# Conditioned feed-forward with expert low-rank second layer, by seven-product block multiplication

A Trainium2 kernel in raw Bass, and a series of changes to it. Each change is traced through the code, then its result is given.

Batches are taken in pairs, and each pair's four input quadrants G11, G22, G12 and G21 go through seven block products in place of eight, first for the conditioned layer and then, after a router has made gates, for a second layer with low-rank expert terms. Every operand of these products is split in two: the scalar engine, or GpSimd for some weights, writes a rounded high part (`act_hi`, `w_hi`), the vector engine writes the remainder (`act_lo`, `w_lo`), and the tensor engine accumulates products in PSUM banks. The combinations `t1` to `t4` are formed partly in place in `src` and partly in `buf3`, and finished quadrants are gathered in `buf1`, `buf2` and `buf3` before they are stored. Each engine's queue is written by hand. Semaphores with running counts, such as `hi_done`, `lo_done` and `bank_done` numbered by `op_no` and `group_no`, order dependent work between queues and within a queue.

## The inputs

The reference program's inputs, by name, type and shape:

~~~text
x: float32 [16, 512, 1024]
cond_1024: float32 [16, 512]
L0_cond_W3: float32 [512, 1024]
L0_cond_b3: float32 [1024]
L0_cond_W2: float32 [1024, 1024]
L0_cond_b2: float32 [1024]
L0_ffn_W_base: float32 [1024, 1024]
L0_ffn_b_base: float32 [1024]
L0_ffn_A_s: float32 [1024, 16]
L0_ffn_B_s: float32 [16, 1024]
L0_ffn_A_r: float32 [6, 1024, 16]
L0_ffn_B_r: float32 [6, 16, 1024]
L0_ffn_W_router: float32 [1024, 6]
L0_ffn_b_router: float32 [6]
~~~

## The kernel

This version passes the check below. Parts that the changes do not touch are left out, as marked.

~~~python
from contextlib import ExitStack
import concourse.bass as bass
from concourse import mybir
F32 = mybir.dt.float32
F32R = mybir.dt.float32r
ALU = mybir.AluOpType
ACT = mybir.ActivationFunctionType
AX = mybir.AxisListType
P = 128
NPROD = 7
H = 4
G11, G22, G12, G21 = range(4)
ONTO = (2, 3, 4, 6)
BATCH_OF = {G11: 0, G21: 0, G12: 1, G22: 1}
HALF_OF = {G11: 0, G21: 1, G12: 0, G22: 1}
C11, C12, C22, C21 = range(4)
GB, GA = range(2)
Q11, Q12, Q21, Q22 = range(4)
def adaln_ffn(nc, xT, condT, w3, b3, w2, b2, wbase, bbase, acat, bcat, brouter, outT, E, R):
    NB, K, _, T = xT.shape
    NP = NB // 2
    D = K * P
    QK = condT.shape[1]
    AC = P
    assert E + (E + 1) * R <= AC
    TT = T // P
    HALF = K // 2
    OPS = NPROD * H
    LAST = NP - 1
    ALL = 2 * NP
    y_dram = nc.dram_tensor("y_scratch", (NB, K, P, T), F32, kind="Internal").ap()
    hw_dram = nc.dram_tensor("hw_scratch", (NB, AC, T), F32, kind="Internal").ap()
    logits_dram = nc.dram_tensor("logits_scratch", (NB, E, T), F32, kind="Internal").ap()
    gates_dram = nc.dram_tensor("gates_scratch", (NB, E, T), F32, kind="Internal").ap()
    with ExitStack() as ctx:
        def sb(name, shape, dt=F32, stack=ctx):
            return stack.enter_context(nc.sbuf_tensor(name, shape, dt))
        def sem(name):
            return ctx.enter_context(nc.semaphore(name))
# ... lines 40 to 121 left out
        ps = ctx.enter_context(nc.psum_tensor("ps", [P, 8, T], F32))
        Z_BANK = 4
        H_BANK = {GA: 6, GB: 7}
        Q_BANK, QT_BANK, WARM_BANK = 4, 6, 0
# ... lines 126 to 133 left out
        q_turned = sem("q_turned")
        q_biased = sem("q_biased")
        q_ready = sem("q_ready")
        first_hi_done = sem("first_hi_done")
        w2_hi_done = sem("w2_hi_done")
        s4_hi_done = sem("s4_hi_done")
        s3_hi_done = sem("s3_hi_done")
        a22_hi_done = sem("a22_hi_done")
        w2_lo_done = sem("w2_lo_done")
        s2_hi_done = sem("s2_hi_done")
        s1_hi_done = sem("s1_hi_done")
        s1_made = sem("s1_made")
        s2_made = sem("s2_made")
        s4_made = sem("s4_made")
        s3_made = sem("s3_made")
        const_step = sem("const_step")
        grow_set = sem("grow_set")
        x_loaded = [sem(f"x_loaded{t}") for t in range(4 * H)]
        first_sum = sem("first_sum")
        first_mean = sem("first_mean")
        first_x1 = sem("first_x1")
        x_scaled = {q: sem(f"x_scaled{q}") for q in (G11, G22, G21)}
        shift_made = [sem(f"shift_made{q}") for q in ("a1", "b2", "t1", "a2")]
        shift2_made = sem("shift2_made")
        t1_made = sem("t1_made")
        t2_made = sem("t2_made")
        t3_made = sem("t3_made")
        t4_made = sem("t4_made")
        hi_done = sem("hi_done")
# ... lines 163 to 216 left out
        def slot(g, n, k):
            return H * ((g + n) % 2) + k
        def op_no(g, n, k):
            return OPS * g + H * n + k + 1
        def used_no(g, n, k):
            return (H - 1) * (NPROD * g + n) + k + 1
        def group_no(g, n, j):
            return OPS * g + H * n + j + 1
        def four(g, j):
            return H * g + j + 1
        def scaled_no(i, q, k):
            return H * (i - (q == G11)) + k + 1
        def y_no(i, c, j):
            return 4 * H * i + H * c + j + 1
        def gate_no(i, w):
            return 2 * i + w + 1
        def loads(g, q, n=0):
            if g < NP:
                return 16 * (g + 1)
            return 16 * (NP + {G11: 1, G21: 1, G12: 3, G22: 2}[q] * (g - NP) + n + 1)
        tile = lambda q, k: H * q + k
        STEPS = 10
        WB_ORDER = (0, 1, 3, 2, 4, 5, 6)
# ... lines 240 to 242 left out
        def _(sp):
            def load_x(i, q, k):
                sp.dma_start(src[:, tile(q, k), :], xT[2 * i + BATCH_OF[q], H * HALF_OF[q] + k]
                             ).then_inc(x_loaded[tile(q, k)], 16)
# ... lines 247 to 257 left out
            def load_next(i, q, k):
                if i < LAST:
                    load_x(i + 1, q, k)
                else:
                    load_y(0, q, k)
            def load_w3(h):
                for k in range(QK):
                    sp.dma_start(w3_raw[:, h, k], w3[h, k]).then_inc(w3_loaded[h * QK + k], 16)
            def load_w2(q, raw, k):
                sp.dma_start(raw[:, k, :], w2[q // 2, H * (q % 2) + k]).then_inc(w2_loaded[H * min(q, Q21) + k], 16)
            def load_quadrant(out, q, done):
                first = K * (q // 2) + H * (q % 2)
                sp.dma_start(out, wbase[first:first + H].rearrange("k p w -> p k w")).then_inc(done, 16)
            def store_logits(i, w):
                sp.wait_ge(h_copied, gate_no(i, w))
                sp.dma_start(logits_dram[2 * i + (w == GB)], h_sb[w][0:E, :]).then_inc(logits_stored, 16)
# ... lines 274 to 280 left out
            def store_gates(i, w):
                sp.wait_ge(gates_ready, gate_no(i, w))
                sp.dma_start(gates_dram[2 * i + (w == GB)].rearrange("e (p t) -> p e t", t=TT), wtok[:]
                             ).then_inc(gates_stored, 16)
            def load_grow(i, w):
                n = gate_no(i, w)
                sp.wait_ge(gates_stored, 16 * n)
                if n > 1:
                    sp.wait_ge(hw_ready, n - 1)
                else:
                    sp.wait_ge(grow_set, 2)
                for e in range(E):
                    sp.dma_start(grow[E + e * R:E + (e + 1) * R, :],
                                 gates_dram[2 * i + (w == GB), e].partition_broadcast(R)).then_inc(grow_loaded, 16)
            def store_hw(i, w):
                sp.wait_ge(hw_ready, gate_no(i, w))
                sp.dma_start(hw_dram[2 * i + (w == GB)], h_sb[w][:]).then_inc(hw_stored[w], 16)
# ... lines 298 to 318 left out
            def store_c11(i, j):
                sp.wait_ge(relu_done, four(i, j))
                sp.dma_start(y_dram[2 * i, j], buf1[:, j, :]).then_inc(buf1_stored[j], 16)
            def pair(i):
# ... lines 323 to 331 left out
                    if i > 0:
                        if j == 0:
                            store_logits(i - 1, GA)
                        elif j == 1:
                            load_logits(i - 1, GA)
                        elif j == 2:
                            store_gates(i - 1, GB)
                if last:
                    load_quadrant(wl_raw[:, 1], Q12, wl_loaded[1])
                for k in range(H if i > 0 else 0):
                    sp.wait_ge(lo_done, op_no(i, 3, k))
                    load_next(i, G12, k)
                    if k == 1:
                        load_grow(i - 1, GB)
                if last:
                    sp.wait_ge(bank_done, group_no(i, 2, H - 1))
                    load_quadrant(wl_raw[:, 2], Q21, wl_loaded[2])
                    load_quadrant(wh_raw[:, 2], Q22, wh_loaded[2])
                for k in range(H):
                    sp.wait_ge(lo_done, op_no(i, 4, k))
                    load_next(i, G22, k)
                if i > 0:
# ... lines 354 to 358 left out
                for k in range(H):
                    sp.wait_ge(lo_done, op_no(i, 5, k))
                    load_next(i, G11, k)
                    if k == 0 and i > 0:
# ... lines 363 to 371 left out
                    load_quadrant(wl_raw[:, 4], Q12, wl_loaded[4])
                for k in range(H):
                    sp.wait_ge(lo_done, op_no(i, 6, k))
                    load_next(i, G21, k)
                    if k == 0 and i > 0:
                        store_hw(i - 1, GA)
                    if k > 0:
                        sp.wait_ge(c22_done, four(i, k - 1))
                        sp.dma_start(y_dram[2 * i + 1, H + k - 1], buf3[:, k - 1, :]).then_inc(buf3_stored[k - 1], 16)
                        if i == 0:
                            load_next(0, G12, k - 1)
                sp.wait_ge(c22_done, four(i, H - 1))
                sp.dma_start(y_dram[2 * i + 1, K - 1], buf3[:, H - 1, :]).then_inc(buf3_stored[H - 1], 16)
                if i == 0:
                    load_next(0, G12, H - 1)
                if last:
                    sp.wait_ge(bank_done, group_no(i, 5, H - 1))
                    load_quadrant(wl_raw[:, 5], Q11, wl_loaded[5])
                    load_quadrant(wh_raw[:, 5], Q21, wh_loaded[5])
                for j in range(H):
                    sp.wait_ge(c21_done, four(i, j))
                    sp.dma_start(y_dram[2 * i, H + j], buf2[:, j, :]).then_inc(buf2_stored[j], 16)
            for i in range(NP):
                pair(i)
# ... lines 396 to 415 left out
            def pair2(p):
# ... lines 417 to 432 left out
                for k in range(H):
                    sp.wait_ge(lo_done, op_no(g, 3, k))
                    sp.dma_start(src[:, tile(G12, k), :], xT[2 * p, k]).then_inc(x_loaded[tile(G12, k)], 16)
                    if k == 1 and p == 0:
                        store_gates(LAST, GB)
# ... lines 438 to 441 left out
                for k in range(H):
                    sp.wait_ge(lo_done, op_no(g, 4, k))
                    sp.dma_start(src[:, tile(G22, k), :], xT[2 * p, H + k]).then_inc(x_loaded[tile(G22, k)], 16)
                for j in range(H):
                    sp.wait_ge(c11_out, four(p, j))
                    sp.dma_start(outT[2 * p, j], buf1[:, j, :]).then_inc(buf1_stored[j], 16)
                    sp.dma_start(src[:, tile(G12, j), :], xT[2 * p + 1, H + j]).then_inc(x_loaded[tile(G12, j)], 16)
                for j in range(H):
                    sp.wait_ge(buf1_stored[j], 16 * (2 * g + 1))
# ... lines 451 to 514 left out
            def w2_high(n, raw, k):
                nc.gpsimd.tensor_copy(w_hi[:, n, k, :], raw[:, k, :]).then_inc(w2_hi_done, 1)
# ... lines 517 to 533 left out
        def _(act):
# ... lines 535 to 547 left out
            def high(g, n, k, first=False):
                func, source, shifted = ACT.Copy, src, False
                if n == 2:
                    source, t = buf3, k
                else:
                    q = {0: G11, 1: G21, 3: G12, 4: G22, 5: G11, 6: G21}[n]
                    t = tile(q, k)
                if n == 2:
                    act.wait_ge(t2_made, four(g, k))
                elif n == 5:
                    act.wait_ge(t3_made, four(g, k))
                elif n == 6:
                    act.wait_ge(t4_made, four(g, k))
                elif g < NP:
                    act.wait_ge(shift_made[q], four(g - (n == 0), k))
                    shifted = True
                elif n == 3:
                    act.wait_ge(t1_made, four(g, k))
                else:
                    act.wait_ge(x_loaded[t], loads(g, q))
                    func = ACT.Copy if n == 0 else ACT.Relu
                if not first:
                    free(g, n, k)
                if shifted:
                    nc.scalar.activation(act_hi[:, slot(g, n, k), :], source[:, t, :], ACT.Identity,
                                         bias=shift[:, t:t + 1]).then_inc(hi_done, 1)
                else:
                    nc.scalar.activation(act_hi[:, slot(g, n, k), :], source[:, t, :], func).then_inc(hi_done, 1)
            def y_high(i, c, j):
                func = ACT.Copy
                if c == C11:
                    act.wait_ge(relu_done, four(i, j))
                elif c == C12:
                    act.wait_ge(c12_done, four(i, j))
                elif c == C22:
                    act.wait_ge(c22_done, four(i, j))
                    func = ACT.Relu
                else:
                    act.wait_ge(c21_done, four(i, j))
                    func = ACT.Relu
                if y_no(i, c, j) > 2:
                    act.wait_ge(y_used, y_no(i, c, j) - 2)
                else:
                    act.wait_ge(a_made, 1)
                buf = {C11: buf1, C12: buf1, C22: buf3, C21: buf2}[c]
                nc.scalar.activation(yhi[:, (y_no(i, c, j) - 1) % 2, :], buf[:, j, :], func).then_inc(yhi_done, 1)
            def copy_p0(g, j):
                act.wait_ge(bank_done, group_no(g, 0, j))
                if g > 0:
                    act.wait_ge(buf1_stored[j], 16 * 2 * g)
                if 0 < g <= NP:
                    act.wait_ge(y_used, y_no(g - 1, C12, j))
                nc.scalar.activation(buf1[:, j, :], ps[:, j, :], ACT.Copy).then_inc(p0_copied, 1)
            def copy_u2(g, j):
                act.wait_ge(bank_done, group_no(g, 2, j))
                if g > 0:
                    act.wait_ge(buf2_stored[j], 16 * g)
                if 0 < g <= NP:
                    act.wait_ge(y_used, y_no(g - 1, C21, j))
                nc.scalar.activation(buf2[:, j, :], ps[:, j, :], ACT.Copy).then_inc(u2_copied, 1)
            def copy_u4(g, j):
                act.wait_ge(bank_done, group_no(g, 3, j))
                if g == 0:
                    nc.scalar.activation(src[:, tile(G12, j), :], ps[:, j, :], ACT.Copy).then_inc(u4_copied, 1)
                    return
                act.wait_ge(t4_made, four(g, j))
                act.wait_ge(t3_made, four(g, j))
                act.wait_ge(lo_done, op_no(g, 2, j))
                nc.scalar.activation(buf3[:, j, :], ps[:, j, :], ACT.Copy).then_inc(u4_copied, 1)
            def relu(i, j):
                act.wait_ge(c11_done, four(i, j))
                nc.scalar.activation(buf1[:, j, :], buf1[:, j, :], ACT.Relu).then_inc(relu_done, 1)
            def c12(i, j):
                act.wait_ge(bank_done, group_no(i, 4, j))
                act.wait_ge(buf1_stored[j], 16 * (2 * i + 1))
                act.wait_ge(y_used, y_no(i, C11, j))
                nc.scalar.activation(buf1[:, j, :], ps[:, j, :], ACT.Relu, bias=b2_sb[:, j:j + 1]
                                     ).then_inc(c12_done, 1)
            def copy_h(i, w):
                act.wait_ge(y_used, y_no(i, C22 if w == GB else C21, H - 1))
                if i > 0:
                    act.wait_ge(hw_stored[w], 16 * i)
                nc.scalar.activation(h_sb[w][:], ps[0:AC, H_BANK[w], :], ACT.Copy).then_inc(h_copied, 1)
            def exponent(i, w):
                act.wait_ge(shift_ready, gate_no(i, w))
                nc.scalar.activation(ex[:], logits[:], ACT.Exp).then_inc(exp_done, 1)
            def first_hi(k):
                act.wait_ge(first_x1, k + 1)
                act.wait_ge(first_mean, k + 1)
                nc.scalar.activation(act_hi[:, slot(0, 0, k), :], src[:, tile(G11, k), :], ACT.Identity,
                                     bias=shift[:, tile(G11, k):tile(G11, k) + 1]).then_inc(hi_done, 1)
            def first_w2(k):
                act.wait_ge(w2_loaded[H * Q11 + k], 16)
                nc.scalar.activation(w_hi[:, 0, k, :], r11[:, k, :], ACT.Copy).then_inc(first_hi_done, 1)
            def first_total(k):
                t = tile(G11, k)
                act.wait_ge(x_loaded[t], 16)
                nc.scalar.activation(src[:, t, :], src[:, t, :], ACT.Copy,
                                     accum_out=vsum[:, t:t + 1]).then_inc(first_sum, 1)
            first_total(0)
            first_w2(0)
            first_hi(0)
            act.wait_ge(q_sum, 2)
            nc.scalar.activation(qrow[:, D // 2:D], ps[0:NB, Q_BANK + 1, :], ACT.Copy).then_inc(q_copied, 1)
            first_total(1)
            first_w2(1)
            first_total(2)
            first_hi(1)
            first_w2(2)
            first_total(3)
            first_hi(2)
            first_w2(3)
            x_scale(0, G21, 0)
            first_hi(3)
            for k in range(1, H):
                x_scale(0, G21, k)
                high(0, 1, k - 1, True)
            high(0, 1, H - 1, True)
            for k in range(H):
                x_scale(0, G22, k)
            for j in range(H):
                copy_p0(0, j)
            def sum_high(n, raw, k):
                act.wait_ge(s2_made if n == 2 else s1_made, k + 1)
                nc.scalar.activation(w_hi[:, n, k, :], raw[:, k, :], ACT.Copy
                                     ).then_inc(s2_hi_done if n == 2 else s1_hi_done, 1)
            sum_high(2, s2, 0)
            sum_high(2, s2, 1)
            high(0, 2, 0)
            sum_high(3, s12, 0)
            sum_high(2, s2, 2)
            high(0, 2, 1)
            sum_high(3, s12, 1)
            sum_high(2, s2, 3)
            high(0, 2, 2)
            sum_high(3, s12, 2)
            sum_high(3, s12, 3)
            high(0, 2, 3)
            for k in range(H):
                high(0, 3, k)
            act.wait_ge(a_loaded, 16)
            nc.scalar.activation(a_hi[:], a_raw[:], ACT.Copy).then_inc(a_hi_made, 1)
            act.wait_ge(bias_loaded, 16 * 4)
            def wb_high(n, k):
                if n == 3:
                    act.wait_ge(bank_done, group_no(LAST, 3, H - 1))
                    act.wait_ge(wb_s1, k + 1)
                elif n == 2:
                    act.wait_ge(wb_s2, k + 1)
# ... lines 697 to 702 left out
                nc.scalar.activation(w_hi[:, n, k, :], wl_raw[:, 2 if n == 3 else n, k, :], ACT.Copy
                                     ).then_inc(wb_hi_done, 1)
            def s3_high(k):
                act.wait_ge(s3_made, k + 1)
                nc.scalar.activation(w_hi[:, 5, k, :], r21[:, k, :], ACT.Copy).then_inc(s3_hi_done, 1)
            def pair(i):
                last = i == LAST
                if i > 0:
                    y_high(i - 1, C21, 0)
                    for j in range(H):
                        high(i, 1, j)
                        if j == 0:
                            copy_h(i - 1, GB)
                        else:
                            y_high(i - 1, C21, j)
                            copy_p0(i, j - 1)
                    copy_p0(i, H - 1)
                if i == 0:
                    for j in range(H):
                        copy_u2(0, j)
                    relu(0, 0)
                    relu(0, 1)
                    for k in range(H):
                        act.wait_ge(s4_made, k + 1)
                        act.wait_ge(w2_lo_done, 2 * H + k + 1)
                        nc.scalar.activation(w_hi[:, 4, k, :], r12[:, k, :], ACT.Copy).then_inc(s4_hi_done, 1)
                        high(0, 4, k)
                    for j in range(H):
                        copy_u4(0, j)
                    y_high(0, C11, 0)
                    relu(0, 2)
                    relu(0, 3)
                    y_high(0, C11, 1)
                    for k in range(H):
                        s3_high(k)
                    y_high(0, C11, 2)
                    high(0, 5, 0)
                    high(0, 5, 1)
                    c12(0, 0)
                    high(0, 5, 2)
                    high(0, 5, 3)
                    y_high(0, C11, 3)
                    c12(0, 1)
                    y_high(0, C12, 0)
                    c12(0, 2)
                    y_high(0, C12, 1)
                    c12(0, 3)
                    for k in range(H):
                        act.wait_ge(w2_lo_done, 4 * H + k + 1)
                        nc.scalar.activation(w_hi[:, 6, k, :], r22[:, k, :], ACT.Copy).then_inc(a22_hi_done, 1)
                    for k in range(H):
                        high(0, 6, k)
# ... lines 755 to 840 left out
            def lr_high_d(p):
                act.wait_ge(hd_made, p + 1)
                act.wait_ge(lr_done, four(p, H - 1))
                nc.scalar.activation(ha_hi[:], hd[:], ACT.Copy).then_inc(lr_hi_done, 1)
            def pair2(p):
# ... lines 846 to 863 left out
                if p == 0:
                    exponent(LAST, GB)
                    act.wait_ge(low_loaded, 16)
                    nc.scalar.activation(low_hi[:], low_raw[:], ACT.Copy).then_inc(low_hi_done, 1)
                lr_high_a(p)
                for j in range(H):
# ... lines 870 to 900 left out
        def _(dve):
            def condition(h):
                part = q1[:, h * HALF:(h + 1) * HALF, :]
                scaled = qn[:, h * HALF:(h + 1) * HALF, :]
                bias = b3_sb[:, h * HALF:(h + 1) * HALF].unsqueeze(2).to_broadcast([P, HALF, NB])
                dve.wait_ge(q_turned, h + 1)
                nc.vector.tensor_tensor(part, q_tok[h], bias, ALU.add).then_inc(q_biased, 1)
                dve.wait_ge(q_biased, 2 * h + 1)
                nc.vector.tensor_scalar(scaled, part, 0.0, float(T), ALU.max, ALU.mult).then_inc(q_biased, 1)
                nc.vector.tensor_scalar(part, part, 0.0, None, ALU.max).then_inc(q_ready, 1)
            def first_w2_low(k):
                dve.wait_ge(first_hi_done, k + 1)
                nc.vector.tensor_tensor(w_lo[:, 0, k, :], r11[:, k, :], w_hi[:, 0, k, :].bitcast(F32),
                                        ALU.subtract).then_inc(w2_lo_done, 1)
            def w2_low(n, raw, ks=range(H)):
                for k in ks:
                    if n == 4:
                        dve.wait_ge(s4_hi_done, k + 1)
                    elif n == 5:
                        dve.wait_ge(s3_hi_done, k + 1)
                    elif n == 6:
                        dve.wait_ge(a22_hi_done, k + 1)
                    elif n == 1:
                        dve.wait_ge(w2_hi_done, k + 1)
                    else:
                        dve.wait_ge(s2_hi_done if n == 2 else s1_hi_done, k + 1)
                    nc.vector.tensor_tensor(w_lo[:, n, k, :], raw[:, k, :], w_hi[:, n, k, :].bitcast(F32),
                                            ALU.subtract).then_inc(w2_lo_done, 1)
            def low(g, n, k):
                s = slot(g, n, k)
                if n == 2:
                    source = buf3[:, k, :]
                else:
                    t = tile({0: G11, 1: G21, 3: G12, 4: G22, 5: G11, 6: G21}[n], k)
                    source = src[:, t, :]
                dve.wait_ge(hi_done, op_no(g, n, k))
                if g < NP and n in (0, 1, 3, 4):
                    nc.vector.scalar_tensor_tensor(act_lo[:, s, :], source, shift[:, t:t + 1],
                                                   act_hi[:, s, :].bitcast(F32), ALU.add,
                                                   ALU.subtract).then_inc(lo_done, 1)
                elif g >= NP and n in (1, 4):
                    nc.vector.scalar_tensor_tensor(act_lo[:, s, :], source, 0.0, act_hi[:, s, :].bitcast(F32),
                                                   ALU.max, ALU.subtract).then_inc(lo_done, 1)
                else:
                    nc.vector.tensor_tensor(act_lo[:, s, :], source, act_hi[:, s, :].bitcast(F32),
                                            ALU.subtract).then_inc(lo_done, 1)
            def t1(g, k):
                t, a = tile(G12, k), tile(G11, k)
                if g < NP:
                    dve.wait_ge(x_loaded[t], 16 * (g + 1))
                    if g > 0:
                        dve.wait_ge(x_scaled[G11], scaled_no(g, G11, k))
                    nc.vector.scalar_tensor_tensor(src[:, t, :], src[:, t, :], qn[:, k, 2 * g + 1:2 * g + 2],
                                                   src[:, a, :], ALU.mult, ALU.subtract,
                                                   accum_out=vsum[:, t:t + 1]).then_inc(t1_made, 1)
                else:
                    dve.wait_ge(x_loaded[t], loads(g, G12))
                    dve.wait_ge(x_loaded[a], loads(g, G11))
                    nc.vector.tensor_tensor(src[:, t, :], src[:, t, :], src[:, a, :], ALU.subtract
                                            ).then_inc(t1_made, 1)
            def t2(g, k):
# ... lines 962 to 971 left out
                else:
                    dve.wait_ge(x_loaded[tile(G22, k)], loads(g, G22))
                    nc.vector.scalar_tensor_tensor(buf3[:, k, :], src[:, tile(G22, k), :], 0.0,
                                                   src[:, tile(G12, k), :], ALU.max, ALU.subtract).then_inc(t2_made, 1)
            def t3(g, k):
                t = tile(G11, k)
                dve.wait_ge(t2_made, four(g, k))
                if g < NP:
                    nc.vector.scalar_tensor_tensor(src[:, t, :], buf3[:, k, :], shift[:, t:t + 1], src[:, t, :],
                                                   ALU.subtract, ALU.subtract).then_inc(t3_made, 1)
                else:
                    nc.vector.tensor_tensor(src[:, t, :], buf3[:, k, :], src[:, t, :], ALU.subtract
                                            ).then_inc(t3_made, 1)
            def t4(g, k):
                dve.wait_ge(lo_done, op_no(g, 1, k))
                if g < NP:
                    t = tile(G21, k)
                    nc.vector.scalar_tensor_tensor(src[:, t, :], src[:, t, :], shift[:, t:t + 1], buf3[:, k, :],
                                                   ALU.add, ALU.subtract).then_inc(t4_made, 1)
                else:
                    nc.vector.scalar_tensor_tensor(src[:, tile(G21, k), :], src[:, tile(G21, k), :], 0.0,
                                                   buf3[:, k, :], ALU.max, ALU.subtract).then_inc(t4_made, 1)
            def add_bank(bank, bias, buf, done):
                nc.vector.scalar_tensor_tensor(buf, ps[:, bank, :], bias, buf, ALU.add, ALU.add).then_inc(done, 1)
            def c11(g, j):
                dve.wait_ge(p0_copied, four(g, j))
                dve.wait_ge(bank_done, group_no(g, 1, j))
                bias = b2_sb if g < NP else bb_sb
                add_bank(Z_BANK + (j % 2 if g > 0 else j), bias[:, j:j + 1], buf1[:, j, :], c11_done)
            def c22(g, j):
                dve.wait_ge(u4_copied, four(g, j))
                dve.wait_ge(bank_done, group_no(g, 5, j))
                bias = b2_sb if g < NP else bb_sb
                if g == 0:
                    dve.wait_ge(t4_made, j + 1)
                    nc.vector.scalar_tensor_tensor(buf3[:, j, :], ps[:, j, :], bias[:, H + j:H + j + 1],
                                                   src[:, tile(G12, j), :], ALU.add, ALU.add).then_inc(c22_done, 1)
                else:
                    add_bank(j, bias[:, H + j:H + j + 1], buf3[:, j, :], c22_done)
            def c21(g, j):
                dve.wait_ge(u2_copied, four(g, j))
                dve.wait_ge(bank_done, group_no(g, 6, j))
                bias = b2_sb if g < NP else bb_sb
                add_bank(j, bias[:, H + j:H + j + 1], buf2[:, j, :], c21_done)
            def y_low(i, c, j):
                if c == C11:
                    dve.wait_ge(buf1_stored[j], 16 * (2 * i + 1))
                elif c == C12:
                    dve.wait_ge(buf1_stored[j], 16 * (2 * i + 2))
                elif c == C22:
                    dve.wait_ge(buf3_stored[j], 16 * (i + 1))
                else:
                    dve.wait_ge(buf2_stored[j], 16 * (i + 1))
                dve.wait_ge(yhi_done, y_no(i, c, j))
                y = {C11: buf1, C12: buf1, C22: buf3, C21: buf2}[c][:, j, :]
                lo = {C11: buf1_lo, C12: buf1_lo, C22: buf3_lo, C21: buf2_lo}[c][:, j, :]
                hi = yhi[:, (y_no(i, c, j) - 1) % 2, :].bitcast(F32)
                if c in (C11, C12):
                    nc.vector.tensor_tensor(lo, y, hi, ALU.subtract).then_inc(ylo_done, 1)
                else:
                    nc.vector.scalar_tensor_tensor(lo, y, 0.0, hi, ALU.max,
                                                   ALU.subtract).then_inc(ylo_done, 1)
            over_experts = [P, TT, E]
            pairs = [P, TT, E, E]
            by_token = lambda v: v[:].rearrange("p e t -> p t e")
            def gate_logits(i, w):
# ... lines 1038 to 1040 left out
                nc.vector.tensor_tensor(tok, tok, br_sb[:, :].unsqueeze(1).to_broadcast(over_experts),
                                        ALU.add).then_inc(gate_step, 1)
                dve.wait_ge(gate_step, STEPS * (n - 1) + 1)
                nc.vector.reduce_max(lmax[:], tok, axis=AX.X).then_inc(gate_step, 1)
                dve.wait_ge(gate_step, STEPS * (n - 1) + 2)
                nc.vector.tensor_tensor(tok, tok, lmax[:, :].unsqueeze(2).to_broadcast(over_experts),
                                        ALU.subtract).then_inc(shift_ready, 1)
            def gate_weights(i, w):
                n = gate_no(i, w)
                step = [2]
                def then_next(ins):
                    step[0] += 1
                    ins.then_inc(gate_step, 1)
                    dve.wait_ge(gate_step, STEPS * (n - 1) + step[0])
# ... lines 1055 to 1072 left out
                assert step[0] == STEPS
            def gate_apply(i, w):
                n = gate_no(i, w)
                h = h_sb[w]
                dve.wait_ge(grow_loaded, 16 * E * n)
                nc.vector.tensor_tensor(h[:], h[:], grow[:], ALU.mult).then_inc(hw_ready, 1)
            nc.vector.memset(zeros[:], 0.0).then_inc(warm_set, 1)
            dve.wait_ge(q_sum, 1)
            nc.vector.tensor_copy(qrow[:, 0:D // 2], ps[0:NB, Q_BANK, :]).then_inc(q_copied, 1)
            dve.wait_ge(bias_loaded, 16)
            condition(0)
            for k in range(H):
                t = tile(G11, k)
                dve.wait_ge(first_sum, k + 1)
                dve.wait_ge(q_ready, 1)
                nc.vector.tensor_scalar(src[:, t, :], src[:, t, :], qn[:, k, 0:1], None,
                                        ALU.mult).then_inc(first_x1, 1)
                nc.vector.tensor_tensor(shift[:, t:t + 1], vsum[:, t:t + 1], q1[:, k, 0:1],
                                        ALU.mult).then_inc(first_mean, 1)
# ... lines 1092 to 1100 left out
            def sums(k):
                dve.wait_ge(w2_loaded[H * Q21 + k], 32)
                nc.vector.tensor_tensor(s12[:, k, :], r21[:, k, :], r22[:, k, :], ALU.add).then_inc(s1_made, 1)
                dve.wait_ge(s1_made, k + 1)
                nc.vector.tensor_tensor(s2[:, k, :], s12[:, k, :], r11[:, k, :], ALU.subtract).then_inc(s2_made, 1)
            sums(0)
            sums(1)
            for k in range(H):
                t2(0, k)
                w2_low(2, s2, (k,))
                low(0, 2, k)
                if k + 2 < H:
                    sums(k + 2)
            dve.wait_ge(bias_loaded, 16 * 4)
            dve.wait_ge(const_step, 2 + E)
            def first_pair():
                for k in range(H):
                    w2_low(3, s12, (k,))
                    low(0, 3, k)
                c11(0, 0)
                c11(0, 1)
                for k in range(H):
                    dve.wait_ge(s2_made, k + 1)
                    dve.wait_ge(w2_lo_done, H + k + 1)
                    nc.vector.tensor_tensor(r12[:, k, :], r12[:, k, :], s2[:, k, :], ALU.subtract).then_inc(s4_made, 1)
                for k in range(H):
                    w2_low(4, r12, (k,))
                    low(0, 4, k)
                dve.wait_ge(a_hi_made, 1)
                nc.vector.tensor_tensor(a_lo[:], a_raw[:], a_hi[:].bitcast(F32), ALU.subtract).then_inc(a_made, 1)
                c11(0, 2)
                c11(0, 3)
                t3(0, 0)
                t3(0, 1)
                y_low(0, C11, 0)
                for k in range(H):
                    nc.vector.tensor_tensor(r21[:, k, :], r11[:, k, :], r21[:, k, :], ALU.subtract).then_inc(s3_made, 1)
                w2_low(5, r21, (0, 1))
                y_low(0, C11, 1)
                t3(0, 2)
                t3(0, 3)
                w2_low(5, r21, (2, 3))
                y_low(0, C11, 2)
                for j in range(H):
                    low(0, 5, j)
                y_low(0, C11, 3)
                for j in range(H):
                    t4(0, j)
                y_low(0, C12, 0)
                c22(0, 0)
                y_low(0, C12, 1)
                c22(0, 1)
                w2_low(6, r22)
                low(0, 6, 0)
                low(0, 6, 1)
                y_low(0, C12, 2)
                low(0, 6, 2)
                low(0, 6, 3)
                c22(0, 2)
                y_low(0, C12, 3)
                c22(0, 3)
            def wb_low(n, k):
                dve.wait_ge(wb_hi_done, wb_no(n, k))
                nc.vector.tensor_tensor(w_lo[:, n, k, :], wl_raw[:, 2 if n == 3 else n, k, :],
                                        w_hi[:, n, k, :].bitcast(F32), ALU.subtract).then_inc(wb_lo_done, 1)
            def wb_sum_1(k):
                dve.wait_ge(wl_loaded[2], 16)
                dve.wait_ge(wh_loaded[2], 16)
                nc.vector.tensor_tensor(wl_raw[:, 2, k, :], wl_raw[:, 2, k, :], wh_raw[:, 2, k, :],
                                        ALU.add).then_inc(wb_s1, 1)
            def wb_sum_2(k):
                dve.wait_ge(wb_lo_done, wb_no(3, k))
                dve.wait_ge(wh_loaded[2], 32)
                nc.vector.tensor_tensor(wl_raw[:, 2, k, :], wl_raw[:, 2, k, :], wh_raw[:, 2, k, :],
                                        ALU.subtract).then_inc(wb_s2, 1)
            def wb_sum_4(k):
                dve.wait_ge(wb_s2, k + 1)
                dve.wait_ge(wl_loaded[4], 16)
                nc.vector.tensor_tensor(wl_raw[:, 4, k, :], wl_raw[:, 4, k, :], wl_raw[:, 2, k, :],
                                        ALU.subtract).then_inc(wb_s4, 1)
            def wb_sum_3(k):
                dve.wait_ge(wl_loaded[5], 16)
                dve.wait_ge(wh_loaded[5], 16)
                nc.vector.tensor_tensor(wl_raw[:, 5, k, :], wl_raw[:, 5, k, :], wh_raw[:, 5, k, :],
                                        ALU.subtract).then_inc(wb_s3, 1)
            def pair(i):
                if i == 0:
# ... lines 1188 to 1276 left out
            def lr_low_a(p):
                dve.wait_ge(lr_hi_done, 3 * p + 1)
                nc.vector.tensor_tensor(ha_lo[:], ha_raw[:], ha_hi[:].bitcast(F32),
                                        ALU.subtract).then_inc(lr_lo_done, 1)
# ... lines 1281 to 1288 left out
            def lr_low_d(p):
                dve.wait_ge(lr_hi_done, 3 * p + 3)
                nc.vector.tensor_tensor(ha_lo[:], hd[:], ha_hi[:].bitcast(F32), ALU.subtract).then_inc(lr_lo_done, 1)
# ... lines 1292 to 1301 left out
            def c12_out(p, j):
                dve.wait_ge(bank_done, group_no(NP + p, 4, j))
                dve.wait_ge(x12_loaded[j], 16 * (p + 1))
                add_bank(j, bb_sb[:, j:j + 1], buf1[:, j, :], c12_done)
# ... lines 1306 to 1405 left out
        def _(pe):
# ... lines 1407 to 1410 left out
            def project(h, ks):
                for k in ks:
                    pe.wait_ge(w3_loaded[h * QK + k], 16)
                    mm = nc.tensor.matmul(ps[0:NB, Q_BANK + h, :], cond_sb[:, k, :], w3_raw[:, h, k, :],
                                          start=(k == 0), stop=(k == QK - 1))
                if k == QK - 1:
                    mm.then_inc(q_sum, 1)
            def turn(h):
                pe.wait_ge(q_copied, h + 1)
                for m in range(HALF):
                    cols = slice((h * HALF + m) * P, (h * HALF + m + 1) * P)
                    tr = nc.tensor.transpose(q_tok[h][:, m, :], qrow[:, cols], ident[0:NB, 0:NB])
                tr.then_inc(q_turned, 1)
            def warm(count):
                for _ in range(count):
                    nc.tensor.matmul(ps[:, WARM_BANK, :], zeros[:, 0:P], zeros[:], start=True, stop=True)
            pe.wait_ge(warm_set, 1)
            warm(8)
            pe.wait_ge(cond_loaded, 16)
            project(0, range(QK))
            project(1, (0, 1))
            pe.wait_ge(const_step, 3)
            turn(0)
            project(1, range(2, QK))
            warm(4)
            def bank_free(g, n, j):
                if n == 0:
                    if g > 0:
                        pe.wait_ge(c21_done, four(g - 1, j))
                elif n == 1:
                    if g == 0:
                        pe.wait_ge(q_ready, 2)
                    elif j >= 2:
                        pe.wait_ge(c11_done, four(g, j - 2))
                    elif g == 1:
                        pe.wait_ge(c11_done, H)
                    elif g <= NP:
                        pe.wait_ge(c11_done, four(g - 1, j + 2))
                    else:
                        pe.wait_ge(c11_low, four(g - NP - 1, j + 2))
                elif n == 2:
                    pe.wait_ge(p0_copied, four(g, j))
                elif n == 3:
                    pe.wait_ge(u2_copied, four(g, j))
                elif n == 4:
                    pe.wait_ge(u4_copied, four(g, j))
                elif n == 5:
                    pe.wait_ge(c12_done, four(g, j))
                else:
                    pe.wait_ge(c22_done, four(g, j))
            def group(g, n, j, low_rank=None):
                bank_free(g, n, j)
                bank = j if n != 1 else Z_BANK + j % 2
                cols = slice(j * P, (j + 1) * P)
                for k in range(H):
                    if j == 0:
                        pe.wait_ge(lo_done, op_no(g, n, k))
                        if g == 0:
                            pe.wait_ge(w2_lo_done, H * n + k + 1)
# ... lines 1470 to 1484 left out
            def first_groups(n):
                onto = n in ONTO
                for k in range(H):
                    pe.wait_ge(lo_done, op_no(0, n, k))
                    pe.wait_ge(w2_lo_done, H * n + k + 1)
                    for j in range(H):
# ... lines 1491 to 1575 left out
def kernel(x, cond_1024, L0_cond_W3, L0_cond_b3, L0_cond_W2, L0_cond_b2, L0_ffn_W_base, L0_ffn_b_base, L0_ffn_A_s,
# ... lines 1577 to 1609 left out
    args = [nc.dram_tensor(n, a.shape, mb.dt.from_np(a.dtype), kind="ExternalInput").ap() for n, a in arrays.items()]
    out = nc.dram_tensor("outT", (nb, k, P, t), mb.dt.from_np(x.dtype), kind="ExternalOutput").ap()
# ... lines 1612 to 1615 left out
~~~

## The check

Each version is built for the chip and then run in the instruction-level simulator with its race detector on. The run must end, and the outputs must be finite and agree with the reference within bounds. A version can fail by a data race (a PSUM bank conflict among them), a semaphore race, a deadlock, NaN or inf, wrong values, a read of memory that it has not written, or a refusal by the build. The simulator fills memory that was never written with NaN and refuses most reads of bytes that still belong to an earlier tile.

## Change 1, to the kernel above

~~~diff
--- before.py
+++ after.py
@@ -1003,7 +1003,6 @@
                 dve.wait_ge(bank_done, group_no(g, 5, j))
                 bias = b2_sb if g < NP else bb_sb
                 if g == 0:
-                    dve.wait_ge(t4_made, j + 1)
                     nc.vector.scalar_tensor_tensor(buf3[:, j, :], ps[:, j, :], bias[:, H + j:H + j + 1],
                                                    src[:, tile(G12, j), :], ALU.add, ALU.add).then_inc(c22_done, 1)
                 else:
@@ -1432,7 +1431,7 @@
             pe.wait_ge(const_step, 3)
             turn(0)
             project(1, range(2, QK))
-            warm(4)
+            warm(2)
             def bank_free(g, n, j):
                 if n == 0:
                     if g > 0:
~~~

The change removes the `t4_made` wait from the first-pair branch of `c22` and shortens the last warm-up run on the tensor engine from `warm(4)` to `warm(2)`. Two things are to be checked: whether every read of `buf3[:, j, :]` by `t4(0, j)` precedes the write by `c22(0, j)`, and whether no later matmul or wait relies on the number of `warm` matmuls into `WARM_BANK`.

`t4(0, j)` reads `buf3[:, j, :]`, writes the G21 tile and raises `t4_made`. In `first_pair` the four `t4` calls stand after `y_low(0, C11, 3)`; `y_low(0, C12, 0)` and `c22(0, 0)` follow. `c22(0, 0)` now has two waits. `u4_copied` at 1 comes from `copy_u4(0, 0)`, which for `g == 0` waits on `bank_done` alone and returns. `bank_done` at `group_no(0, 5, 0)` = 21 stands for product 5, whose last vector inputs are the `low(0, 5, k)` results, queued ahead of every `t4`. Neither wait covers `t4(0, 0)`, nor do the waits of `y_low(0, C12, 0)`, which follow `c12(0, 0)` and product 4, so the write of `buf3[:, 0, :]` has no semaphore behind that read.

Each `warm` matmul multiplies `zeros` with `start=True` and carries no `then_inc`. Two leave `WARM_BANK` as four do, and no wait counts them.

The Trainium skill's page "VectorE: DVE Perf Modes" reports that one intervening operation removes its measured same-engine read-after-write hazard. This pair is a write after a read, and three more `t4` calls and `y_low(0, C12, 0)` intervene, so the page gives no sign of harm on a chip. The race detector still requires the missing semaphore.

Verdict: it fails with a data race.

Result: the version failed with a data race.

~~~text
RaceCondition: Single-core race (core 0)
WRITE(buf3) without proper synchronization with prior op READ(buf3) which is DVE instruction #102, but this WRITE is only synchronized with DVE instructions through #100.
Prior Instruction I-5371 : DVE TensorScalarPtr wait:S[lo_done]>=5 out=[dt.float32@src_set+6144:[[8192, 128], [1, 512]]] in=[dt.float32@src_set+6144:[[8192, 128], [1, 512]], dt.float32@shift_set+12:[[16, 128], [1, 1]], dt.float32@buf3_set:[[2048, 128], [1, 512]]] op0=AluOpType.add reverse0=False op1=AluOpType.subtract reverse1=False apply_transpose=False is_tensor_scalar_addr=False is_scalar_tensor_tensor=True is_tensor_tensor_scan=False negate_second_output=False  update:S[t4_made]++1
[cut]
~~~

## Change 2, to the kernel above

~~~diff
--- before.py
+++ after.py
@@ -1123,29 +1123,33 @@
                     dve.wait_ge(s2_made, k + 1)
                     dve.wait_ge(w2_lo_done, H + k + 1)
                     nc.vector.tensor_tensor(r12[:, k, :], r12[:, k, :], s2[:, k, :], ALU.subtract).then_inc(s4_made, 1)
-                for k in range(H):
-                    w2_low(4, r12, (k,))
-                    low(0, 4, k)
+                t3(0, 0)
+                t4(0, 0)
+                w2_low(4, r12)
+                for j in range(H):
+                    low(0, 4, j)
+                def s3(k):
+                    nc.vector.tensor_tensor(r21[:, k, :], r11[:, k, :], r21[:, k, :], ALU.subtract).then_inc(s3_made, 1)
+                t3(0, 1)
+                t4(0, 1)
                 dve.wait_ge(a_hi_made, 1)
                 nc.vector.tensor_tensor(a_lo[:], a_raw[:], a_hi[:].bitcast(F32), ALU.subtract).then_inc(a_made, 1)
                 c11(0, 2)
                 c11(0, 3)
-                t3(0, 0)
-                t3(0, 1)
                 y_low(0, C11, 0)
+                t3(0, 2)
+                t4(0, 2)
                 for k in range(H):
-                    nc.vector.tensor_tensor(r21[:, k, :], r11[:, k, :], r21[:, k, :], ALU.subtract).then_inc(s3_made, 1)
+                    s3(k)
+                y_low(0, C11, 1)
+                t3(0, 3)
+                t4(0, 3)
                 w2_low(5, r21, (0, 1))
-                y_low(0, C11, 1)
-                t3(0, 2)
-                t3(0, 3)
+                y_low(0, C11, 2)
                 w2_low(5, r21, (2, 3))
-                y_low(0, C11, 2)
                 for j in range(H):
                     low(0, 5, j)
                 y_low(0, C11, 3)
-                for j in range(H):
-                    t4(0, j)
                 y_low(0, C12, 0)
                 c22(0, 0)
                 y_low(0, C12, 1)
~~~

The change issues the `t3` and `t4` calls of `first_pair` earlier, in pairs, splits `w2_low(4, r12)` from `low(0, 4, j)`, and reorders `s3`, `y_low` and `w2_low(5, r21)`. Two things are to be checked: whether all earlier readers of the G11 and G21 tiles of `src` finish before `t3` and `t4` overwrite them, and whether the new vector order can progress against the scalar order of `y_high` and `s3_high`.

Pair 0's scaled G11 tile `k` is read by `first_hi(k)`, `low(0, 0, k)` and `t1(0, k)`. Ahead of the new `t3(0, 0)`, `c11(0, 0)` waits for `bank_done` 5, past product 0, which consumed `lo_done` 1 to 4; each of those followed its `hi_done`. `high(0, 3, k)` reads the result of `t1(0, k)` behind `shift_made`, and `low(0, 3, k)`, also ahead, waits for that `hi_done`. For G21, `t4(0, k)` itself waits for `lo_done` 5 + `k`, and the `t3` in front of it waits for `t2_made`. `c22` keeps its `t4_made` wait. Between the four `s4_hi_done` copies that `w2_low(4, r12)` awaits stand only `high(0, 4, k)` calls, which reuse operand 2's slots and need nothing from `low(0, 4, j)`.

`y_high(0, C11, 0)` needs `a_made`, and `relu(0, 2)` and `relu(0, 3)` need `c11_done` 3 and 4; the vector queue raises all of these before `y_low(0, C11, 0)`. All `s3` calls precede `y_low(0, C11, 1)`, so every `s3_high` can run. `y_high(0, C11, 2)` needs `y_used` 1. Product 5 waits in `bank_free` on `c12_done` 1, and `c12(0, 0)` waits on that same `y_used`, so this projection precedes product 5. The kernel above already has `y_low(0, C11, 2)` ahead of every `low(0, 5, j)`, so the store that it awaits needs none of them. Hence `y_low(0, C11, 2)` may stand before `w2_low(5, r21, (2, 3))`, and no circle forms.

Verdict: it passes the check.

Result: the version passed the check.

## Change 3, to the kernel above

~~~diff
--- before.py
+++ after.py
@@ -718,17 +718,23 @@
                             copy_p0(i, j - 1)
                     copy_p0(i, H - 1)
                 if i == 0:
-                    for j in range(H):
-                        copy_u2(0, j)
                     relu(0, 0)
                     relu(0, 1)
+                    for j in range(H):
+                        act.wait_ge(lo_done, op_no(0, 2, H - 1))
+                        sum_high(3, s12, j)
+                    for j in range(H):
+                        high(0, 3, j)
+                    for j in range(H):
+                        copy_u2(0, j)
                     for k in range(H):
                         act.wait_ge(s4_made, k + 1)
                         act.wait_ge(w2_lo_done, 2 * H + k + 1)
                         nc.scalar.activation(w_hi[:, 4, k, :], r12[:, k, :], ACT.Copy).then_inc(s4_hi_done, 1)
+                    for k in range(H):
                         high(0, 4, k)
-                    for j in range(H):
-                        copy_u4(0, j)
+                    copy_u4(0, 0)
+                    copy_u4(0, 1)
                     y_high(0, C11, 0)
                     relu(0, 2)
                     relu(0, 3)
@@ -1432,7 +1438,7 @@
             pe.wait_ge(const_step, 3)
             turn(0)
             project(1, range(2, QK))
-            warm(4)
+            warm(2)
             def bank_free(g, n, j):
                 if n == 0:
                     if g > 0:
~~~

The change reorders the scalar engine's first-pair work, placing `sum_high(3, s12, j)` and `high(0, 3, j)` there, altering the `copy_u4` calls, and shortens a warm-up. Two things are to be checked: whether each `sum_high(3, s12, k)` and `high(0, 3, k)` is issued once, so that `s1_hi_done` and `hi_done` keep their numbering, and whether `u4_copied` reaches every count that `c22(0, j)` awaits.

The scalar preamble already issues `sum_high(3, s12, 0)` to `sum_high(3, s12, 3)` and the loop `high(0, 3, k)`, and the diff leaves them there. Operands 0 to 3 bring `hi_done` to 16. The added loop issues `high(0, 3, j)` again and raises it to 17 through 20, so `high(0, 4, 0)` makes count 21.

On the vector queue `low(0, 4, 0)` waits for `op_no(0, 4, 0)` = 17, a count that the repeated `high(0, 3, 0)` supplies. It stands behind `w2_low(4, r12, (0,))`, which waits for `s4_hi_done` 1. The scalar queue now makes all four `s4_hi_done` copies before any `high(0, 4, k)`. After the first copy `low(0, 4, 0)` is free to read `act_hi` slot 0, while three more copies stand before the write of that slot. The read is unordered with the write and can take operand 2's old contents.

A second fault lies in `copy_u4`: only two calls remain, so `u4_copied` stops at 2 where `c22(0, 2)` waits for 3. That call is near the end of `first_pair`, far behind `low(0, 4, 0)`, so the race is met first.

Verdict: it fails with a data race.

Result: the version failed with a data race.

~~~text
RaceCondition: Single-core race (core 0)
READ(act_hi) without proper synchronization with prior op WRITE(act_hi) which is Activation instruction #65, but this READ is only synchronized with Activation instructions through #61.
Prior Instruction I-2185 : ACT Activation wait:S[op_used]>=7 out=[dt.float32r@act_hi_set:[[4096, 128], [1, 512]]] in=[dt.float32@src_set+2048:[[8192, 128], [1, 512]], dt.float32@shift_set+4:[[16, 128], [1, 1]], 1, 0] func=ActivationFunctionType.Identity  update:S[hi_done]++1
[cut]
~~~

## Change 4, to the kernel above

~~~diff
--- before.py
+++ after.py
@@ -338,10 +338,10 @@
                             store_gates(i - 1, GB)
                 if last:
                     load_quadrant(wl_raw[:, 1], Q12, wl_loaded[1])
-                for k in range(H if i > 0 else 0):
+                for k in range(H):
                     sp.wait_ge(lo_done, op_no(i, 3, k))
                     load_next(i, G12, k)
-                    if k == 1:
+                    if k == 1 and i > 0:
                         load_grow(i - 1, GB)
                 if last:
                     sp.wait_ge(bank_done, group_no(i, 2, H - 1))
@@ -378,12 +378,8 @@
                     if k > 0:
                         sp.wait_ge(c22_done, four(i, k - 1))
                         sp.dma_start(y_dram[2 * i + 1, H + k - 1], buf3[:, k - 1, :]).then_inc(buf3_stored[k - 1], 16)
-                        if i == 0:
-                            load_next(0, G12, k - 1)
                 sp.wait_ge(c22_done, four(i, H - 1))
                 sp.dma_start(y_dram[2 * i + 1, K - 1], buf3[:, H - 1, :]).then_inc(buf3_stored[H - 1], 16)
-                if i == 0:
-                    load_next(0, G12, H - 1)
                 if last:
                     sp.wait_ge(bank_done, group_no(i, 5, H - 1))
                     load_quadrant(wl_raw[:, 5], Q11, wl_loaded[5])
@@ -1432,7 +1428,7 @@
             pe.wait_ge(const_step, 3)
             turn(0)
             project(1, range(2, QK))
-            warm(4)
+            warm(2)
             def bank_free(g, n, j):
                 if n == 0:
                     if g > 0:
~~~

The change issues the first pair's `load_next(0, G12, k)` after `lo_done` of operand 3 instead of after the `c22` stores, and shortens a warm-up. Two things are to be checked: whether the queue's earlier wait on `lo_done` holds back no transfer that operand 3 needs, and whether `src[:, tile(G12, k), :]` has no remaining use by `copy_u4(0, k)` or `c22(0, k)` when the load writes it.

`lo_done` 13 to 16 is raised by `low(0, 3, k)`. In `pair(0)` of the queue the loop that follows waits for `op_no(0, 4, k)`, 17 to 20, before its loads, so everything behind it was already held by a later count. Between the two lie only the `last` quadrant loads, which bring second-layer weights. No transfer that operand 3 needs is held back.

For `g == 0`, `copy_u4(0, k)` writes bank `k` into `src[:, tile(G12, k), :]` after one wait, `bank_done` at `group_no(0, 3, k)` = 13 + `k`. Product 3 itself consumes `lo_done` 13 to 16, so `load_next(0, G12, 0)`, released at 13, can be issued before that copy runs. The load writes the same tile, and `copy_u4` never waits for the second increment of `x_loaded[tile(G12, k)]`.

The two writes are unordered. If the load lands after the copy and before `c22(0, k)` reads, that call adds newly loaded input in place of the product. If the copy lands last, it destroys the values just loaded for later work. Both orders are wrong, beginning with tile `k` = 0.

Verdict: it fails with a data race.

Result: the version failed with a data race.

~~~text
RaceCondition: Single-core race (core 0)
WRITE(src) without proper synchronization with prior op WRITE(src) that updates x_loaded8 to 32, but this WRITE only waited on x_loaded8 >= 16. The prior op is SDMA packets on HWDGE queue of SP (qSPDynamicHW) engines 0,1,2,3,4,5,6,7,8,9,10,11,12,13,14,15 (#48 on engine 0).
Prior Instruction I-103 :  SP DMACopy wait:S[lo_done]>=13 out=[dt.float32@src_set+4096:[[8192, 128], [1, 512]]] in=[dt.float32@in_xT_set+1572864:[[512, 128], [1, 512]]] queue=qSPDynamicHW mode=Copy oob_is_err=True cce_op=AluOpType.bypass single_packet=False ant_dge_precooked=True  update:S[x_loaded8]+=16
Current Instruction I-2176 : ACT Activation wait:S[bank_done]>=13 out=[dt.float32@src_set+4096:[[8192, 128], [1, 512]]] in=[dt.float32@ps_set:[[4096, 128], [1, 512]], 0, 1, 0] func=ActivationFunctionType.Copy  update:S[u4_copied]++1
~~~

## Change 5, to the kernel above

~~~diff
--- before.py
+++ after.py
@@ -140,8 +140,7 @@
         s3_hi_done = sem("s3_hi_done")
         a22_hi_done = sem("a22_hi_done")
         w2_lo_done = sem("w2_lo_done")
-        s2_hi_done = sem("s2_hi_done")
-        s1_hi_done = sem("s1_hi_done")
+        s_hi_done = sem("s_hi_done")
         s1_made = sem("s1_made")
         s2_made = sem("s2_made")
         s4_made = sem("s4_made")
@@ -150,6 +149,7 @@
         grow_set = sem("grow_set")
         x_loaded = [sem(f"x_loaded{t}") for t in range(4 * H)]
         first_sum = sem("first_sum")
+        later_sums = sem("later_sums")
         first_mean = sem("first_mean")
         first_x1 = sem("first_x1")
         x_scaled = {q: sem(f"x_scaled{q}") for q in (G11, G22, G21)}
@@ -338,10 +338,10 @@
                             store_gates(i - 1, GB)
                 if last:
                     load_quadrant(wl_raw[:, 1], Q12, wl_loaded[1])
-                for k in range(H if i > 0 else 0):
+                for k in range(H):
                     sp.wait_ge(lo_done, op_no(i, 3, k))
                     load_next(i, G12, k)
-                    if k == 1:
+                    if k == 1 and i > 0:
                         load_grow(i - 1, GB)
                 if last:
                     sp.wait_ge(bank_done, group_no(i, 2, H - 1))
@@ -378,12 +378,8 @@
                     if k > 0:
                         sp.wait_ge(c22_done, four(i, k - 1))
                         sp.dma_start(y_dram[2 * i + 1, H + k - 1], buf3[:, k - 1, :]).then_inc(buf3_stored[k - 1], 16)
-                        if i == 0:
-                            load_next(0, G12, k - 1)
                 sp.wait_ge(c22_done, four(i, H - 1))
                 sp.dma_start(y_dram[2 * i + 1, K - 1], buf3[:, H - 1, :]).then_inc(buf3_stored[H - 1], 16)
-                if i == 0:
-                    load_next(0, G12, H - 1)
                 if last:
                     sp.wait_ge(bank_done, group_no(i, 5, H - 1))
                     load_quadrant(wl_raw[:, 5], Q11, wl_loaded[5])
@@ -649,7 +645,6 @@
             first_hi(0)
             act.wait_ge(q_sum, 2)
             nc.scalar.activation(qrow[:, D // 2:D], ps[0:NB, Q_BANK + 1, :], ACT.Copy).then_inc(q_copied, 1)
-            first_total(1)
             first_w2(1)
             first_total(2)
             first_hi(1)
@@ -669,22 +664,15 @@
                 copy_p0(0, j)
             def sum_high(n, raw, k):
                 act.wait_ge(s2_made if n == 2 else s1_made, k + 1)
-                nc.scalar.activation(w_hi[:, n, k, :], raw[:, k, :], ACT.Copy
-                                     ).then_inc(s2_hi_done if n == 2 else s1_hi_done, 1)
+                nc.scalar.activation(w_hi[:, n, k, :], raw[:, k, :], ACT.Copy).then_inc(s_hi_done, 1)
             sum_high(2, s2, 0)
             sum_high(2, s2, 1)
             high(0, 2, 0)
-            sum_high(3, s12, 0)
             sum_high(2, s2, 2)
             high(0, 2, 1)
-            sum_high(3, s12, 1)
             sum_high(2, s2, 3)
             high(0, 2, 2)
-            sum_high(3, s12, 2)
-            sum_high(3, s12, 3)
             high(0, 2, 3)
-            for k in range(H):
-                high(0, 3, k)
             act.wait_ge(a_loaded, 16)
             nc.scalar.activation(a_hi[:], a_raw[:], ACT.Copy).then_inc(a_hi_made, 1)
             act.wait_ge(bias_loaded, 16 * 4)
@@ -718,24 +706,34 @@
                             copy_p0(i, j - 1)
                     copy_p0(i, H - 1)
                 if i == 0:
-                    for j in range(H):
-                        copy_u2(0, j)
                     relu(0, 0)
                     relu(0, 1)
+                    for j in range(H):
+                        act.wait_ge(lo_done, op_no(0, 2, H - 1))
+                        sum_high(3, s12, j)
+                    for j in range(H):
+                        high(0, 3, j)
+                    for j in range(H):
+                        copy_u2(0, j)
                     for k in range(H):
                         act.wait_ge(s4_made, k + 1)
                         act.wait_ge(w2_lo_done, 2 * H + k + 1)
                         nc.scalar.activation(w_hi[:, 4, k, :], r12[:, k, :], ACT.Copy).then_inc(s4_hi_done, 1)
+                    for k in range(H):
                         high(0, 4, k)
-                    for j in range(H):
-                        copy_u4(0, j)
+                    copy_u4(0, 0)
+                    copy_u4(0, 1)
                     y_high(0, C11, 0)
                     relu(0, 2)
                     relu(0, 3)
+                    copy_u4(0, 2)
                     y_high(0, C11, 1)
-                    for k in range(H):
-                        s3_high(k)
+                    s3_high(0)
+                    s3_high(1)
                     y_high(0, C11, 2)
+                    s3_high(2)
+                    copy_u4(0, 3)
+                    s3_high(3)
                     high(0, 5, 0)
                     high(0, 5, 1)
                     c12(0, 0)
@@ -923,7 +921,7 @@
                     elif n == 1:
                         dve.wait_ge(w2_hi_done, k + 1)
                     else:
-                        dve.wait_ge(s2_hi_done if n == 2 else s1_hi_done, k + 1)
+                        dve.wait_ge(s_hi_done, H * (n - 2) + k + 1)
                     nc.vector.tensor_tensor(w_lo[:, n, k, :], raw[:, k, :], w_hi[:, n, k, :].bitcast(F32),
                                             ALU.subtract).then_inc(w2_lo_done, 1)
             def low(g, n, k):
~~~

The change merges `s1_hi_done` and `s2_hi_done` into `s_hi_done`, reorders first-pair scalar work, moves the G12 loads earlier, removes `first_total(1)` and declares `later_sums`. Two things are to be checked: whether `vsum` for `tile(G11, 1)` is still written and `first_sum` reaches every awaited count, and whether `src[:, tile(G12, k), :]` is free of `copy_u4` and `c22` use when reloaded.

For pair 0 the G11 columns of `vsum` come from `first_total(k)`, through `accum_out=vsum[:, t:t + 1]`, and each call raises `first_sum` once. With `first_total(1)` gone, calls 0, 2 and 3 remain: three increments. Declaring `later_sums` writes no column.

The vector loop waits for `first_sum` at `k + 1`. Trip 0 passes after `first_total(0)` and lets `first_hi(0)` through. The scalar queue goes on to `first_w2(1)` and `first_total(2)`, which brings the count to 2. Trip 1 takes this as its own signal and multiplies `vsum[:, t:t + 1]` for `tile(G11, 1)`, a column that nothing has written, so it reads uninitialized memory.

The scaling just before it has lost its direct wait on the load of that tile too, but the count of 2 comes from `first_total(2)`, which waited for a later load of the same shape on the same queue, while nothing fills the column. Later faults remain. Trip 3 waits for `first_sum` 4 against three increments, but it stands two trips behind that read. The G12 loads are now released by `lo_done` 13 + `k`, while `copy_u4(0, k)` still writes the same `src` tiles after only a `bank_done` wait; operand 3 is formed long after this opening loop. The `vsum` read is met first.

Verdict: it reads memory that it has not written, or goes out of bounds.

Result: the version read memory that it had not written, or went out of bounds.

~~~text
RuntimeError: Attempt to read data for sbuf tensor vsum (id: 45) accessed memory that's uninitialized
~~~
